# A change to a kernel

A Trainium2 kernel in raw Bass. Each change is traced through the code before it is run; then its result is given, and at the end why.

## The inputs

From the reference program:

~~~python
kernel_name = 'mk_cond_resid_d4_seqx_r2_8e0f27'
~~~

The reference program's inputs, by name, type and shape:

~~~text
x: float32 [4, 1024, 512]
cond_1024: float32 [4, 512]
L0_cond_Wx: float32 [512, 512]
L0_cond_Wh: float32 [512, 512]
L0_cond_b: float32 [512]
L1_cond_conv_b: float32 [512]
L1_cond_Wp: float32 [512, 128]
L1_cond_bp: float32 [128]
L1_cond_Ws: float32 [512, 64]
L1_cond_bs: float32 [64]
L1_cond_A_log: float32 [64]
L1_cond_dt_log: float32 [64]
L1_cond_Wo: float32 [64, 512]
L1_cond_bo: float32 [512]
L2_cond_Wx: float32 [512, 2048]
L2_cond_Wh: float32 [512, 2048]
L2_cond_b: float32 [2048]
L3_cond_base_layer: float32 [512, 512]
L3_cond_w1: float32 [512, 512]
L3_cond_b1: float32 [512]
L3_cond_w2: float32 [512, 8192]
L3_cond_b2: float32 [8192]
L3_cond_ln_g: float32 [512]
L3_cond_ln_b: float32 [512]
~~~

## The kernel

This version passes the check below. Parts that the changes do not touch are left out, as marked.

~~~python
import numpy as np
import concourse.bass as bass
from concourse import mybir
from contextlib import ExitStack
F32 = mybir.dt.float32
F16 = mybir.dt.float16
U32 = mybir.dt.uint32
ALU = mybir.AluOpType
ACT = mybir.ActivationFunctionType
AX = mybir.AxisListType
RMAX = bass.bass_isa.ReduceOp.max
P = 128
NB, T, D = 4, 1024, 512
CT = 32
NCH = T // CT
TOK = NB * CT
KB = D // P
QC = 32
NQ = P // QC
G = 4
GB = G * KB
NS = 64
TAPS = 4
RANK = 8
LN_EPS = 1e-5
H_SCALE = 4096.0
R_SCALE = 8192.0
NH = 2
HB = KB // NH
HG = G * HB
HW = HG * QC
RW = KB * QC
LO = 16
XS = 2 * LO
PIECES = [(a, a + 4) for a in range(0, CT, 4)]
W2C = 2048
W2G = 2 * D * RANK // W2C
W2N = W2G * KB
WQ = W2C // NQ
DP = WQ // RANK
W2BUFS = 3
VROWS = 56
XT_STEP = 4
HALO_STEP = 14
OUT_STEPS = [5, 11, 28, 29]
OUT_FREE_STEP = 8
SSM_MMS = [("u", TAPS - 1, b) for b in range(KB)] + [(c, k, b) for c in "BC" for k in range(TAPS) for b in range(KB)]
SSM_CUTS = [0, 9, 18, 27, 36]
EXP_STEP = 2
SERIES_STEP = 3
CT_STEP = 5
L0_STEPS = [6, 7, 8, 10]
X1_STEP = 6
WO_STEP = 9
X2_STEP = 10
HOLD_STEPS = [30, 31]
HS = CT * NB // 2
HT = HS // 2
LOG1P = (1.9999999998028126, 0.66666679307440023, 0.39998690902876916, 0.28620722106320493, 0.21393250697162652, 0.24413067815745709)
ARRIVE_STEP = 20
L2_STEP = 12
W1_STEP = 1
GELU_STEP = 2
W2_STEPS = [5 + -(-5 * q // 4) for q in range(W2N)]
LMAX_STEP = 5
LMAX_W = 1024
LMAX_N = KB * G * D // LMAX_W
LSCALE_STEP = LMAX_STEP + LMAX_N
LSPLIT_STEP = LSCALE_STEP + 3
H0_STEPS = [LSPLIT_STEP + G * (k + 1) for k in range(KB)]
WPK_STEP = 3
CB_STEP = 9
SSM_PREP_STEP = CT - 1
LAYER_STEP = CT
FIRST_HOLD = 6
def chunk_work(i):
    return dict(rnn=0 <= i < NCH, l0=i >= 0 and i + 1 < NCH, l0_after=i >= 0 and i + 2 < NCH, mid=1 <= i <= NCH,
                lstm=2 <= i <= NCH + 1, out=3 <= i <= NCH + 2)
FIRST_FULL, LAST_FULL = 4, NCH - 3
assert (LAST_FULL + 1 - FIRST_FULL) % 2 == 0
HEAD = list(range(0, FIRST_FULL))
TAIL = list(range(LAST_FULL + 1, NCH + 3))
def resid_stack_kernel(nc, x, cond, l0_Wx, l0_Wh, l0_b, conv_b, Wp, bp, Ws, bs, A_log, dt_log, Wo, bo,
                       l2_Wx, l2_Wh, l2_b, base, w1, b1, w2, b2, ln_g, ln_b, out):
    ctx = ExitStack()
    with ctx:
        def sb(name, shape, dt=F32):
            return ctx.enter_context(nc.sbuf_tensor(name, shape, dt))
        def pb(name):
            return ctx.enter_context(nc.psum_tensor(name, [P, 512], F32))
        def sem(name):
            return ctx.enter_context(nc.semaphore(name))
        stage = sb("stage", [P, 3 * 2048])
        def reuse(at):
            return stage[:, at * KB * TOK:(at + 1) * KB * TOK]
# ... lines 96 to 101 left out
        layer = sb("layer_plus_2I", [P, NB, KB, D])
        vrow = sb("vector_rows", [VROWS, P])
        nrow = sb("state_rows", [5, NS])
        b2r = sb("b2_rows", [W2G * NQ, WQ])
        vecT = sb("vectors", [P, VROWS])
        nvec = sb("state_vectors", [P, 5])
        condT = vecT[:, 0:KB * NB].rearrange("p (n k) -> p k n", k=KB)
        b_rnn, b_lstm, b_conv, b_out, b1T, ln_gT, ln_bT = [vecT[:, a:a + w] for a, w in
            ((16, KB), (20, GB), (36, KB), (40, KB), (44, KB), (48, KB), (52, KB))]
# ... lines 111 to 120 left out
        ident = sb("ident", [P, P])
# ... lines 122 to 129 left out
        def hidden(v):
            return v.rearrange("p (b t n) -> p b t n", b=KB, t=CT)
        HALO = TAPS - 1
# ... lines 133 to 159 left out
        spw = sb("softplus_work", [P, 9, 2])
        whl32 = wxl
        xl_flat = [t[:, :, :, :].rearrange("p t g n -> p (t g n)") for t in xl]
        w1s = xl_flat[1].rearrange("p (k n) -> p k n", k=KB)
        w2s = [layer[:, q, :, :].rearrange("p k d -> p (k d)") for q in range(W2BUFS)]
        whr32 = layer[:, W2BUFS - 1, :, :]
        xw = xl_flat[0].rearrange("p (e r a d) -> p e r a d", e=2, r=RANK, d=DP)
        xab = sb("x_a", [RANK, NB, D])
        xbb = xl_flat[1][0:RANK, :].rearrange("p (n d) -> p n d", n=NB)
        baseI = layer[:, NB - 1, :, :]
        crow, lnc, lnq = [t[0:NB, :, :, :].rearrange("p b t n -> p (b t n)") for t in (x2, x2s[0], x3s[0])]
        stat = sb("ln_stat", [NB, 8])
        aeT = sb("aeT", [P, KB, QC])
        hmT = sb("hmT", [P, KB, QC])
        hm_arg = sb("hm_arg", [P, KB, QC])
        psL0, psL1, psR, psOut, psX, psS, psA, psB = [pb(n) for n in
            ("ps_lstm0", "ps_lstm1", "ps_rnn", "ps_out", "ps_x", "ps_ssm", "ps_lstm_in_a", "ps_lstm_in_b")]
        psL = (psL0, psL1)
        arg_r = psR[:, RW:RW + KB * NB].rearrange("p (g n) -> p g n", n=NB)
        arg = [psL0[:, HW + h * HG * NB:HW + (h + 1) * HG * NB].rearrange("p (g n) -> p g n", n=NB) for h in range(NH)]
        psI = (psA, psB)
        d_rnnw, d_rnnx, d_x0, d_rows, d_crow, d_lstmw, d_w1, d_wx, d_ssm, d_xab, d_base, d_b2 = [sem(n) for n in
            ("d_rnnw", "d_rnnx", "d_x0", "d_rows", "d_crow", "d_lstmw", "d_w1", "d_wx", "d_ssm", "d_xab", "d_base", "d_b2")]
        d_w2 = [sem(f"d_w2_{q}") for q in range(W2BUFS)]
        q_id, q_vec, q_cleared = [sem(n) for n in ("q_id", "vec_chain", "cleared")]
        (rows_mm, x0_mm, x0_t, xr0_mm, rmax, rmax_all, r_scaled, r_hi, r_split, rnn_h0_mm, ln_var, ln_std, ln_rows, ln_mm, ln_t,
         w1_mm, hm_t, hm_ready, w2_mm, xw_ready, lmax_s, lmax_all, l_scaled, l_src, l_hi, l_split, lstm_h0_mm, ab_exp,
         ssm_consts, layer_mm, layer_ready, wpk_ready, cb_mm, cb_ready, lmax_row, lmax_top) = [sem(n) for n in (
            "rows_mm", "x0_mm", "x0_ready", "xr0_mm", "rnn_max", "rnn_max_all", "rnn_scaled", "rnn_hi", "rnn_split", "rnn_h0_mm",
            "ln_var", "ln_std", "ln_rows", "ln_mm", "ln_ready", "w1_mm", "hm_arg_ready", "hm_ready", "w2_mm", "xw_ready", "lstm_max",
            "lstm_max_all", "lstm_scaled", "lstm_src", "lstm_hi", "lstm_split", "lstm_h0_mm", "ab_exp", "ssm_consts",
            "layer_mm", "layer_ready", "wpk_ready", "cb_mm", "cb_ready", "lstm_max_row", "lstm_max_top")]
        arrive = sem("engines_arrived")
# ... lines 193 to 206 left out
        def rows(w):
            return w.rearrange("(k p) n -> p k n", p=P)
        def pipeline(eng, body):
            for i in range(NCH + 3):
                body(i, i % 2, i, chunk_work(i), chunk_work(i - 1))
        def next_chunk(eng, name):
            eng.wait_ge(go[name], 1)
            eng.sem_clear(go[name])
        @block.sync
        def _(sp):
            x_v = x.rearrange("n (i t) d -> i n t d", t=CT)
            out_v = out.rearrange("n (i t) d -> i n t d", t=CT)
            def load_w2(q):
                g, k = q // KB, q % KB
                sp.dma_start(w2s[q % W2BUFS], w2[P * k:P * (k + 1), W2C * g:W2C * (g + 1)]).then_inc(d_w2[q % W2BUFS], 16)
            sp.dma_start(xrow[:, :], x_v[0]).then_inc(d_x0, 16)
            sp.dma_start(whr32, rows(l0_Wh)).then_inc(d_rnnw, 16)
            sp.dma_start(wxr[:, :, :], rows(l0_Wx)).then_inc(d_rnnx, 16)
            sp.wait_ge(d_rows, 16 * 12)
            sp.dma_start(w1s, rows(w1)).then_inc(d_w1, 16)
            sp.dma_start(wp[:, :, :], rows(Wp)).then_inc(d_ssm, 16)
            sp.dma_start(ws[:, :, :], rows(Ws)).then_inc(d_ssm, 16)
            for h in range(2):
                sp.dma_start(wo2[NS * h:NS * (h + 1), :], Wo[:, :]).then_inc(d_ssm, 16)
            sp.dma_start(whl32[:, :, :], rows(l2_Wh)).then_inc(d_lstmw, 16)
            for q in range(W2BUFS - 1):
                load_w2(q)
            def body(i, par, known, w, p):
                S, S_last = sets[par], sets[1 - par]
                if known == 1:
                    sp.wait_ge(l_split, NH * KB * G)
                    sp.wait_ge(lstm_h0_mm, KB)
                    sp.dma_start(wxl[:, :, :], rows(l2_Wx)).then_inc(d_wx, 16)
                if w["l0_after"]:
                    sp.wait_ge(S["xT_mm"], 1)
                    sp.dma_start(xrow[:, :], x_v[i + 2]).then_inc(S["next_x_arrived"], 16)
                if known == 0:
                    sp.wait_ge(r_split, KB)
                    sp.wait_ge(rnn_h0_mm, 1)
                    for q in range(W2BUFS - 1, W2N):
                        if q >= W2BUFS:
                            sp.wait_ge(w2_mm, q - W2BUFS + 1)
                        load_w2(q)
                    sp.dma_start(baseI, rows(base)).then_inc(d_base, 16)
                    sp.wait_ge(w1_mm, 1)
                    for e, dst in ((0, xab[:, :, :]), (1, xbb)):
                        sp.wait_ge(xw_ready, W2G // 2 * (e + 1))
                        for q in range(NQ):
                            for n in range(NB):
                                sp.dma_start(dst[:, n, :].rearrange("r (a q d) -> r a q d", q=NQ, d=DP)[:, :, q, :],
                                             xw[QC * q + n:QC * q + n + 1, e, :, :, :]).then_inc(d_xab, 16)
                if p["out"]:
                    sp.wait_ge(S_last["out_stored"], 16 * NB)
                sp.wait_ge(arrive, 4)
                sp.sem_clear(set_range[1 - par])
                sp.sem_clear(arrive)
                for e in go.values():
                    sp.sem_inc(e, 1)
                if w["out"]:
                    sp.wait_ge(S["out_ready"], 1)
                    for n in range(NB):
                        sp.dma_start(out_v[i - 3, n], orow[CT * n:CT * (n + 1), :]).then_inc(S["out_stored"], 16)
# ... lines 269 to 271 left out
        def _(pool):
# ... lines 273 to 281 left out
            def body(_i, par, known, w, p):
                S, S_last = sets[par], sets[1 - par]
                n = [0]
                def step(ins):
                    n[0] += 1
                    ins.then_inc(S["pool_done"], 1)
                    pool.wait_ge(S["pool_done"], n[0])
                Q = nc.gpsimd
                def fill(s):
                    for h in range(NH):
                        if s >= 2:
                            pool.wait_ge(S[f"lstm_summed{h}"], s - 1)
                        elif p["lstm"]:
                            pool.wait_ge(S_last[f"lstm_summed{h}"], CT - 1 + s)
                        Q.tensor_copy(tr[h][s % 2][:, :, XS:XS + NB],
                                      xl[par][:, s, h * HG:(h + 1) * HG, :]).then_inc(S[f"lstm_in_ready{h}"], 1)
                def fill_rnn(s):
                    if s >= 2:
                        pool.wait_ge(S["rnn_summed"], s - 1)
                    else:
                        if p["rnn"]:
                            pool.wait_ge(S_last["rnn_summed"], CT - 1 + s)
                        if s == 0 and p["l0"]:
                            pool.wait_ge(S_last["l0_ready"], KB)
                        if s == 0 and known == 0:
                            pool.wait_ge(x0_t, 1 + KB)
                    Q.tensor_copy(tr_r[s % 2][:, :, XS:XS + NB], xr[par][:, :, s, :]).then_inc(S["rnn_x_filled"], 1)
                def x1_piece(a, z, par=par, S=S):
                    pool.wait_ge(S["rnn_tanh"], z)
                    Q.tensor_tensor(x1T[par][:, :, HALO + a:HALO + z, :], xT[par][:, :, a:z, :], hr[:, :, a:z, :], ALU.add
                                    ).then_inc(S["x1_ready"], 1)
                def x3_piece(a, z, par=par, S=S):
                    for h in range(NH):
                        pool.wait_ge(S[f"lstm_h_ready{h}"], z)
                    Q.tensor_tensor(x3s[par][:, :, a:z, :], x2s[par][:, :, a:z, :], hl[:, :, a:z, :], ALU.add
                                    ).then_inc(S["x3_ready"], 1)
# ... lines 318 to 329 left out
                for s in range(CT):
# ... lines 331 to 333 left out
                        fill_rnn(s + 2)
                    if s == ARRIVE_STEP:
                        pool.sem_inc(arrive, 1)
                    if w["rnn"] and w["mid"] and s == HALO_STEP:
                        pool.wait_ge(S_last["x1_ready"], len(PIECES))
                        step(Q.tensor_copy(x1T[par][:, :, 0:HALO, :], x1T[1 - par][:, :, CT:CT + HALO, :]))
                    for a, z in PIECES:
                        if w["rnn"] and s == z:
                            if w["lstm"]:
                                pool.wait_ge(S["lstm_mm0"], s + 1)
                            x1_piece(a, z)
                        if w["lstm"] and s == z + 1:
                            pool.wait_ge(S["lstm_mm0"], s + 1)
                            x3_piece(a, z)
                next_chunk(pool, "pool")
            pipeline(pool, body)
        @block.scalar
        def _(act):
# ... lines 352 to 356 left out
            act.dma_start(vrow[36:40, :], row(conv_b, P)).then_inc(d_rows, 16)
            act.dma_start(vrow[40:44, :], row(bo, P)).then_inc(d_rows, 16)
            act.dma_start(vrow[44:48, :], row(b1, P)).then_inc(d_rows, 16)
            act.dma_start(vrow[48:52, :], row(ln_g, P)).then_inc(d_rows, 16)
            act.dma_start(vrow[52:56, :], row(ln_b, P)).then_inc(d_rows, 16)
            act.dma_start(nrow[0:2, :], row(bp, NS)).then_inc(d_rows, 16)
            act.dma_start(nrow[2:3, :], row(bs, NS)).then_inc(d_rows, 16)
            act.dma_start(nrow[3:4, :], row(A_log, NS)).then_inc(d_rows, 16)
            act.dma_start(nrow[4:5, :], row(dt_log, NS)).then_inc(d_rows, 16)
            act.dma_start(b2r[:, :], row(b2, WQ)).then_inc(d_b2, 16)
            act.wait_ge(ln_var, 1)
            nc.scalar.activation(stat[:, 3:4], stat[:, 2:3], ACT.Sqrt).then_inc(ln_std, 1)
            act.wait_ge(x0_mm, 1)
            nc.scalar.activation(xT[0].rearrange("p b t n -> p b n t"),
                                 psX[:, :].rearrange("p (b n t) -> p b n t", b=KB, n=NB), ACT.Identity).then_inc(x0_t, 1)
            act.dma_start(xrow[:, :], x.rearrange("n (i t) d -> i n t d", t=CT)[1]).then_inc(x_arrived, 16)
            nc.scalar.activation(stat[:, 6:7], stat[:, 2:3], ACT.Tanh).then_inc(ln_std, 1)
            act.wait_ge(r_scaled, 1)
            for k in range(KB):
# ... lines 376 to 386 left out
            A = nc.scalar
            def body(_i, par, known, w, p):
                S, S_last = sets[par], sets[1 - par]
                def hidden_layer():
                    act.wait_ge(hm_t, 1)
                    for m in range(KB):
                        A.activation(hmT[:, m, 0:NB], hm_arg[:, m, 0:NB], ACT.Gelu, bias=b1T[:, m:m + 1]).then_inc(hm_ready, 1)
                def low_rank_rows(g):
                    act.wait_ge(w2_mm, KB * (g + 1))
                    A.activation(xw[:, g // (W2G // 2), :, g % (W2G // 2), :],
                                 (psB, psOut)[g % 2][:, 0:WQ].rearrange("p (d r) -> p r d", r=RANK), ACT.Copy).then_inc(xw_ready, 1)
                def lstm_weights(u):
                    k, g = u // G, u % G
                    src = whl32[:, k, g * D:(g + 1) * D]
                    if u == 0:
                        act.wait_ge(l_scaled, 1)
                    A.activation(src, src, ACT.Identity, scale=lgate[:, g // (G - 1):g // (G - 1) + 1]).then_inc(l_src, 1)
                    act.wait_ge(l_src, u + 1)
                    for h in range(NH):
                        A.activation(whl[:, k, h, 0, :, g * HB * QC:(g + 1) * HB * QC].rearrange("p j (b c) -> p j b c", b=HB),
                                     src.rearrange("p (h b j c) -> p h j b c", h=NH, b=HB, j=NQ)[:, h], ACT.Copy).then_inc(l_hi, 1)
                def gates(h, s):
                    act.wait_ge(S[f"lstm_summed{h}"], s + 1)
                    A.activation(gate[h][:, 0:G, :].rearrange("p g q -> p (g q)"), psL0[:, HW + h * HG * NB:HW + (h + 1) * HG * NB],
                                 ACT.Tanh, scale=gate_scale).then_inc(S[f"lstm_gated{h}"], 1)
                def out_gate(h, s):
                    act.wait_ge(S[f"lstm_gated{h}"], s + 1)
                    A.activation(o_s[h][:, :], gate[h][:, 2, :], ACT.Copy, scale=H_SCALE, bias=H_SCALE)
                def tanh_cell(h, s):
                    act.wait_ge(S[f"lstm_cell{h}"], s + 1)
                    A.activation(tc[h][:, :], cell[h], ACT.Tanh, scale=0.5).then_inc(S[f"lstm_tanhc{h}"], 1)
                for s in range(CT):
# ... lines 419 to 425 left out
                    if s == 0 and p["rnn"]:
                        act.wait_ge(S_last["x1_ready"], len(PIECES))
                    if w["rnn"]:
                        act.wait_ge(S["rnn_summed"], s + 1)
                        A.activation(hr[:, :, s, :], arg_r, ACT.Tanh, scale=rnn_scale).then_inc(S["rnn_tanh"], 1)
                    if s == ARRIVE_STEP:
                        act.sem_inc(arrive, 1)
                    if known == 0:
                        if s == GELU_STEP:
                            hidden_layer()
                        if s in W2_STEPS and W2_STEPS.index(s) % KB == KB - 1:
                            low_rank_rows(W2_STEPS.index(s) // KB)
                        if LSPLIT_STEP <= s < LSPLIT_STEP + KB * G:
                            lstm_weights(s - LSPLIT_STEP)
                        if WPK_STEP <= s < WPK_STEP + TAPS * KB // 2:
                            if s == WPK_STEP:
                                act.wait_ge(d_ssm, 16 * 4)
                            for u in range(2 * (s - WPK_STEP), 2 * (s - WPK_STEP + 1)):
                                k, b = u // KB, u % KB
                                A.activation(wpk[:, k, b, :], wp[:, b, :], ACT.Copy, scale=condT[:, b, k:k + 1]).then_inc(wpk_ready, 1)
                        if s == SSM_PREP_STEP - 1:
                            A.activation(spw[:, 0, :], ab, ACT.Abs).then_inc(ab_exp, 1)
                            act.wait_ge(ab_exp, 1)
                            A.activation(spw[:, 1, :], spw[:, 0, :], ACT.Exp, scale=-1.0).then_inc(ab_exp, 1)
                            act.reg_load(gate_scale, unscale[0:1, 1:2].bitcast(U32))
                    if w["l0"]:
                        if s == XT_STEP + 1:
                            act.wait_ge(S["xT_mm"], 1)
# ... lines 454 to 500 left out
        def _(vec):
            n = [0]
            def prep(ins, wait=True):
                n[0] += 1
                ins.then_inc(q_vec, 1)
                if wait:
                    vec.wait_ge(q_vec, n[0])
            V = nc.vector
            CLEAR = [hrs[:, :, :], hls[:, :, :], cell[0], cell[1], st0[:, :], x1T[0][:, :, :, :], psL0[:, :], psL1[:, :], psR[:, :],
# ... lines 510 to 523 left out
            def scales(e, hs):
                prep(V.tensor_scalar(wpow[:, e:e + 1], wmaxa[:, e:e + 1], 1e-18, None, ALU.max))
                prep(V.tensor_scalar(wpow[:, e:e + 1].bitcast(U32), wpow[:, e:e + 1].bitcast(U32), 0x7F800000, None, ALU.bitwise_and))
                prep(V.tensor_scalar(wscale[:, e:e + 1].bitcast(U32), wpow[:, e:e + 1].bitcast(U32), 0x7F800000, None, ALU.bitwise_xor))
                prep(V.tensor_scalar(wscale[:, e:e + 1], wscale[:, e:e + 1], 4096.0, None, ALU.mult), wait=False)
                prep(V.tensor_scalar(unscale[:, e:e + 1], wpow[:, e:e + 1], 0.5 / 4096.0 / hs, None, ALU.mult))
# ... lines 530 to 547 left out
                    ins = V.scalar_tensor_tensor(out=lo[:, j], in0=src[:, j], scalar=wscale[:, 0:1], in1=hi[:, j],
                                                 op0=ALU.mult, op1=ALU.subtract)
                ins.then_inc(r_split, 1)
            vec.wait_ge(ln_mm, 1)
            for k in range(KB):
                V.tensor_scalar(aeT[:, k, 0:NB], psS[:, 64 + NB * k:64 + NB * (k + 1)], ln_gT[:, k:k + 1], ln_bT[:, k:k + 1],
                                ALU.mult, ALU.add).then_inc(ln_t, 1)
            def prepare(r):
                if r == W1_STEP:
                    vec.wait_ge(w1_mm, 1)
                    V.transpose(hm_arg[:, :, :], psB[:, 0:RW].rearrange("p (g c) -> p g c", c=QC)).then_inc(hm_t, 1)
                if LMAX_STEP <= r < LMAX_STEP + LMAX_N:
                    u = r - LMAX_STEP
                    if u == 0:
                        vec.wait_ge(d_lstmw, 16)
                    prep(V.tensor_reduce(lmax[:, u:u + 1], whl32[:, :, :].rearrange("p k n -> p (k n)")[:, LMAX_W * u:LMAX_W * (u + 1)],
                                         AX.X, ALU.max, apply_absolute_value=True), wait=(u == LMAX_N - 1))
                    if u == LMAX_N - 1:
                        V.tensor_reduce(wmax[:, 1:2], lmax[:, :], AX.X, ALU.max).then_inc(lmax_s, 1)
# ... lines 567 to 615 left out
                        prep(V.tensor_scalar(decay1[:, :], decay1[:, :], -1.0, 1.0, ALU.mult, ALU.add))
                        prep(V.memset(decay[:, :], 1.0))
                        V.tensor_scalar(decay[:, :], decay[:, :], decay1[:, :], None, ALU.mult).then_inc(ssm_consts, 1)
                if r == LAYER_STEP:
                    vec.wait_ge(d_base, 16)
                    vec.wait_ge(q_id, 2)
                    for b in range(KB):
                        d = baseI[:, b, P * b:P * (b + 1)]
                        prep(V.scalar_tensor_tensor(out=d, in0=ident[:, :], scalar=2.0, in1=d, op0=ALU.mult, op1=ALU.add), wait=(b == KB - 1))
                if r > LAYER_STEP and (r - LAYER_STEP) % 2 == 1:
                    u = (r - LAYER_STEP) // 2
                    vec.wait_ge(layer_mm, u + 1)
                    V.tensor_tensor(layer[:, u // KB, u % KB, :], psOut[:, :], baseI[:, u % KB, :], ALU.add
                                    ).then_inc(layer_ready, 1)
            def body(_i, par, known, w, p):
                S, S_last = sets[par], sets[1 - par]
                n = [0]
                def mark(ins):
                    n[0] += 1
                    ins.then_inc(S["vec_done"], 1)
                    return n[0]
                def half(t, h):
                    return t[:, h * HB:(h + 1) * HB]
                def transpose(h, s):
                    if known == 2 and s == 0:
                        vec.wait_ge(lstm_h0_mm, KB)
                    vec.wait_ge(S[f"lstm_mm{h}"], s + 1)
                    return mark(V.transpose(tr[h][s % 2][:, :, 0:QC], psL[h][:, 0:HW].rearrange("p (g c) -> p g c", c=QC)))
                def reduce(h, s, at):
                    vec.wait_ge(S["vec_done"], at)
                    three = tr[h][s % 2][:, :, :].rearrange("p g (s n) -> p g s n", n=NB)[:, :, 0:XS // NB + 1:LO // NB, :]
                    V.tensor_reduce(arg[h], three.rearrange("p g s n -> p g n s"), AX.X, ALU.add
                                    ).then_inc(S[f"lstm_summed{h}"], 1)
                def products(h, s):
                    vec.wait_ge(S[f"lstm_gated{h}"], s + 1)
                    return mark(V.scalar_tensor_tensor(out=prod[h][:, :, :], in0=gate[h][:, 0:2, :], scalar=1.0,
                                                       in1=gate[h][:, G - 1:G + 1, :], op0=ALU.add, op1=ALU.mult))
                def new_cell(h, at):
                    vec.wait_ge(S["vec_done"], at)
                    V.scalar_tensor_tensor(out=cell[h], in0=prod[h][:, 1, :], scalar=0.5, in1=prod[h][:, 0, :],
                                           op0=ALU.mult, op1=ALU.add).then_inc(S[f"lstm_cell{h}"], 1)
                def next_x_filled(h, s):
                    if s + 1 < CT:
                        vec.wait_ge(S[f"lstm_in_ready{h}"], s + 2)
                def tanh_done(h, s):
                    vec.wait_ge(S[f"lstm_tanhc{h}"], s + 1)
                o3 = [t[:, :].rearrange("p (b n) -> p b n", b=HB) for t in o_s]
                t3 = [t[:, :].rearrange("p (b n) -> p b n", b=HB) for t in tc]
                def h_part(h, s):
                    return mark(V.tensor_tensor(half(hl, h)[:, :, s, :], o3[h], t3[h], ALU.mult))
                def hi_part(h):
                    return mark(V.tensor_tensor(half(hls, h)[:, :, 0:NB], o3[h], t3[h], ALU.mult))
                def lo_part(h, s, at):
                    vec.wait_ge(S["vec_done"], at)
                    V.tensor_tensor(half(hls, h)[:, :, LO:LO + NB], half(hl, h)[:, :, s, :], half(hls, h)[:, :, 0:NB], ALU.subtract
                                    ).then_inc(S[f"lstm_h_ready{h}"], 1)
# ... lines 672 to 718 left out
                def series(out_, in_, c, x_):
                    vec.wait_ge(S["vec_done"], m_p[0])
                    m_p[0] = mark(V.scalar_tensor_tensor(out=out_, in0=in_, scalar=c, in1=x_, op0=ALU.add, op1=ALU.mult))
                def scan(j):
                    dv = drive.rearrange("p (t n) -> p t n", n=2)
                    return mark(V.tensor_tensor_scan(states[:, :, j], decay[:, :], dv[:, :, j], st0[:, j:j + 1], ALU.mult, ALU.add))
                m_den, m_q, m_p = [0], [0], [0]
                def transpose_rnn(s):
                    if known == 0 and s == 0:
                        vec.wait_ge(rnn_h0_mm, 1)
                    vec.wait_ge(S["rnn_x_filled"], s + 1)
                    vec.wait_ge(S["rnn_mm"], s + 1)
                    return mark(V.transpose(tr_r[s % 2][:, :, 0:QC], psR[:, 0:RW].rearrange("p (g c) -> p g c", c=QC)))
                def reduce_rnn(s, at):
                    vec.wait_ge(S["vec_done"], at)
                    three = tr_r[s % 2][:, :, :].rearrange("p g (s n) -> p g s n", n=NB)[:, :, 0:XS // NB + 1:LO // NB, :]
                    V.tensor_reduce(arg_r, three.rearrange("p g s n -> p g n s"), AX.X, ALU.add).then_inc(S["rnn_summed"], 1)
                def rnn_hi(S_, s):
                    vec.wait_ge(S_["rnn_tanh"], s + 1)
                    V.tensor_scalar(hrs[:, :, 0:NB], hr[:, :, s, :], R_SCALE, None, ALU.mult).then_inc(S_["rnn_h_hi"], 1)
                def rnn_lo(S_, s):
                    vec.wait_ge(S_["rnn_h_hi"], s + 1)
                    V.scalar_tensor_tensor(out=hrs[:, :, LO:LO + NB], in0=hr[:, :, s, :], scalar=R_SCALE, in1=hrs[:, :, 0:NB],
                                           op0=ALU.mult, op1=ALU.subtract).then_inc(S_["rnn_h_ready"], 1)
# ... lines 743 to 793 left out
        def _(pe):
            mm = nc.tensor.matmul
            def hold(n, bank=psS):
                for _ in range(n):
                    mm(bank[:, 3 * TOK:4 * TOK], ident[:, :], ident[:, :], start=True, stop=True)
# ... lines 799 to 818 left out
            for k in range(KB):
                last = mm(psS[:, 64 + NB * k:64 + NB * (k + 1)], lnc[:, P * k:P * (k + 1)], ident[0:NB, 0:NB], start=True, stop=True)
            last.then_inc(ln_mm, 1)
            def light(r):
                s = r % CT
                if r < CT:
                    return (r > 0 and s not in (XT_STEP, CB_STEP) and r not in W2_STEPS and r not in H0_STEPS
                            and s not in L0_STEPS)
                return s == X2_STEP + 1
            def prepare(r):
                if r == W1_STEP:
                    pe.wait_ge(d_w1, 16)
                    pe.wait_ge(ln_t, KB)
                    pe.wait_ge(x0_t, 1 + KB)
                    for k in range(KB):
                        for j in range(NQ):
                            last = mm(psB[QC * j:QC * (j + 1), 0:RW], aeT[:, k, :], w1s[:, k, :].rearrange("p (b j c) -> p j b c", j=NQ, c=QC)[:, j],
                                      start=(k == 0), stop=(k == KB - 1), tile_position=(0, QC * j))
                    last.then_inc(w1_mm, 1)
                if r in W2_STEPS:
                    q = W2_STEPS.index(r)
                    g, k = q // KB, q % KB
                    if q == 0:
                        pe.wait_ge(hm_ready, KB)
                        pe.wait_ge(d_b2, 16)
                    if k == 0 and g >= 2:
                        pe.wait_ge(xw_ready, g - 1)
                    pe.wait_ge(d_w2[q % W2BUFS], 16 * (q // W2BUFS + 1))
                    out_ = (psB, psOut)[g % 2]
                    for c in range(NQ):
                        last = mm(out_[QC * c:QC * (c + 1), 0:WQ], hmT[:, k, :], w2s[q % W2BUFS][:, WQ * c:WQ * (c + 1)],
                                  start=(k == 0), stop=False, tile_position=(0, QC * c))
                    if k == KB - 1:
                        for c in range(NQ):
                            pick = ident[0:W2G * NQ, g * NQ + c:g * NQ + c + 1].to_broadcast([W2G * NQ, QC])
                            last = mm(out_[QC * c:QC * (c + 1), 0:WQ], pick, b2r[:, :], start=False, stop=True, tile_position=(0, QC * c))
                    last.then_inc(w2_mm, 1)
                if r == CB_STEP:
                    pe.wait_ge(d_ssm, 16 * 4)
# ... lines 858 to 869 left out
                if r in H0_STEPS:
                    k = H0_STEPS.index(r)
                    if k == 0:
                        pe.wait_ge(cb_ready, 1)
                        pe.wait_ge(l_scaled, 1)
                    pe.wait_ge(l_src, G * (k + 1))
                    w5 = whl32[:, k, :].rearrange("p (g h b j c) -> p h j g b c", g=G, h=NH, b=HB, j=NQ)
                    for h in range(NH):
                        for j in range(NQ):
                            last = mm(psL[h][QC * j:QC * j + LO + NB, 0:HW], cond_l[:, k, :], w5[:, h, j],
                                      start=(k == 0), stop=(k == KB - 1), tile_position=(0, QC * j))
                    last.then_inc(lstm_h0_mm, 1)
                if r >= LAYER_STEP and (r - LAYER_STEP) % 2 == 0:
                    u = (r - LAYER_STEP) // 2
                    if u == 0:
                        pe.wait_ge(d_xab, 16 * 2 * NQ * NB)
                        pe.wait_ge(xw_ready, W2G)
                    if u >= 1:
                        pe.wait_ge(layer_ready, u)
                    w_ = xab[:, u // KB, P * (u % KB):P * (u % KB + 1)]
                    mm(psOut[:, :], w_, xbb[:, u // KB, :], start=True, stop=True).then_inc(layer_mm, 1)
            def body(_i, par, known, w, p):
                S, S_last = sets[par], sets[1 - par]
                for s in range(CT):
# ... lines 894 to 899 left out
                        def products(h, k, parts=(0, 1)):
                            for e in parts:
                                for j in range(NQ):
                                    ins = mm(psL[h][QC * j:QC * j + LO + NB, 0:HW], hls[:, k, :], whl[:, k, h, e, j, :],
                                             start=(k == 0 and e == 0), stop=(k == KB - 1 and e == 1), tile_position=(0, QC * j))
                            return ins
# ... lines 906 to 941 left out
                                                  start=(k == 0 and e == 0), stop=(k == KB - 1 and e == 1), tile_position=(0, QC * j))
                            last.then_inc(S["rnn_mm"], 1)
                    if known in (0, 1):
                        prepare(CT * known + s)
                    if w["out"] and s in OUT_STEPS:
                        k = OUT_STEPS.index(s)
                        if k == 0:
                            pe.wait_ge(S_last["x3_ready"], len(PIECES))
                            if known == 3:
                                pe.wait_ge(layer_ready, NB * KB)
                            if p["out"]:
                                pe.wait_ge(S_last["out_ready"], 1)
                        for n in range(NB):
# ... lines 955 to 966 left out
                    if w["mid"] and s < len(SSM_CUTS) - 1:
# ... lines 968 to 973 left out
                        for q in range(SSM_CUTS[s], SSM_CUTS[s + 1]):
# ... lines 975 to 977 left out
                            for h in range(2):
                                o_ = dict(u=psS[NS * h:NS * (h + 1), HS:2 * HS], B=psS[NS * h:NS * (h + 1), 0:HS],
                                          C=psB[NS * h:NS * (h + 1), 0:HS])[c]
# ... lines 981 to 1031 left out
def x_transpose(mm, xrow, psX, ident, b):
    w_ = xrow[:, P * b:P * (b + 1)]
    return mm(psX[:, TOK * b:TOK * (b + 1)], w_, ident[:, :], start=True, stop=True)
def rnn_in(mm, wxr, xT, psI, m, k):
    w_ = wxr[:, k, P * m:P * (m + 1)]
    return mm(psI[:, TOK * m:TOK * (m + 1)], w_, xT[:, k, :, :].rearrange("p t n -> p (t n)"),
              start=(k == 0), stop=(k == KB - 1))
N_CLEAR = 13
_INS = ['x', 'cond_1024', 'L0_cond_Wx', 'L0_cond_Wh', 'L0_cond_b', 'L1_cond_conv_b', 'L1_cond_Wp', 'L1_cond_bp',
# ... lines 1041 to 1043 left out
def kernel(**inputs):
# ... lines 1045 to 1048 left out
    for name in _INS:
        a = np.ascontiguousarray(inputs[name])
        arrays[f"in_{name}"] = a
        args.append(nc.dram_tensor(f"in_{name}", a.shape, mybir.dt.from_np(a.dtype), kind="ExternalInput").ap())
    out = nc.dram_tensor("out_0", (NB, T, D), F32, kind="ExternalOutput").ap()
# ... lines 1054 to 1057 left out
~~~

## The check

Each version is built for the chip and then run in the instruction-level simulator with its race detector on. The run must end, and the outputs must be finite and agree with the reference within bounds. A version can fail by a data race, a semaphore race, a deadlock, NaN or inf, wrong values, a read of memory that it has not written, or a refusal by the build. The simulator fills memory that was never written with NaN and refuses most reads of bytes that still belong to an earlier tile. The race detector takes semaphore waits and drains, with what follows from them, as order. Queue order serves between TensorE's matmuls and transposes, except in the row-tile case below; on another engine it does not order a compute instruction's write after an earlier compute instruction's read, whatever the distance. It also counts as data races, when nothing orders them, two engines on one PSUM bank and 32-partition quadrant, reads included; two matmuls from different row tiles of one tiling mode into one bank and quadrant; and two Pool instructions in which different Q7 cores both read or both write the same 16 partitions, the cores being counted from each operand's start partition. A wait on an engine's compute instruction covers its earlier compute instructions. Most reads of SBUF or PSUM bytes last written under another tensor's name are refused, padding included.

## Change 1, to the kernel above

~~~diff
--- before.py
+++ after.py
@@ -59,20 +59,27 @@
 LOG1P = (1.9999999998028126, 0.66666679307440023, 0.39998690902876916, 0.28620722106320493, 0.21393250697162652, 0.24413067815745709)
 ARRIVE_STEP = 20
 L2_STEP = 12
-W1_STEP = 1
-GELU_STEP = 2
-W2_STEPS = [5 + -(-5 * q // 4) for q in range(W2N)]
-LMAX_STEP = 5
+W1_STEP = 9
+GELU_STEP = 10
+W2_STEPS = [11, 12, 13, 14, 15, 16, 17, 18, 19, 20, 21, 23, 24, 25, 27, 28]
+LMAX_STEP = 7
 LMAX_W = 1024
 LMAX_N = KB * G * D // LMAX_W
 LSCALE_STEP = LMAX_STEP + LMAX_N
 LSPLIT_STEP = LSCALE_STEP + 3
 H0_STEPS = [LSPLIT_STEP + G * (k + 1) for k in range(KB)]
 WPK_STEP = 3
-CB_STEP = 9
-SSM_PREP_STEP = CT - 1
-LAYER_STEP = CT
+CB_STEP = 5
+AB_EXP_STEP = 1
+SSM_PREP_STEP = AB_EXP_STEP + 1
+EXP_TABLE_STEP = GELU_STEP + 2
+GATE_SCALE_STEP = CT - 2
+BASE_STEP = CT + 4
+LAYER_STEPS = [CT + s for s in [5, 10, 11, 11] + list(range(12, 28)) + [28] * 3 + [29] * 3 + [30] * 3 + [31] * 3]
+LAYER_W = D // 2
+LAYER_ALT = 6
 FIRST_HOLD = 6
+assert len(LAYER_STEPS) == NB * KB * D // LAYER_W and len(W2_STEPS) == W2N
 def chunk_work(i):
     return dict(rnn=0 <= i < NCH, l0=i >= 0 and i + 1 < NCH, l0_after=i >= 0 and i + 2 < NCH, mid=1 <= i <= NCH,
                 lstm=2 <= i <= NCH + 1, out=3 <= i <= NCH + 2)
@@ -102,7 +109,6 @@
         layer = sb("layer_plus_2I", [P, NB, KB, D])
         vrow = sb("vector_rows", [VROWS, P])
         nrow = sb("state_rows", [5, NS])
-        b2r = sb("b2_rows", [W2G * NQ, WQ])
         vecT = sb("vectors", [P, VROWS])
         nvec = sb("state_vectors", [P, 5])
         condT = vecT[:, 0:KB * NB].rearrange("p (n k) -> p k n", k=KB)
@@ -165,6 +171,7 @@
         whr32 = layer[:, W2BUFS - 1, :, :]
         xw = xl_flat[0].rearrange("p (e r a d) -> p e r a d", e=2, r=RANK, d=DP)
         xab = sb("x_a", [RANK, NB, D])
+        b2q = xl_flat[1].rearrange("p (g n) -> p g n", g=W2G)
         xbb = xl_flat[1][0:RANK, :].rearrange("p (n d) -> p n d", n=NB)
         baseI = layer[:, NB - 1, :, :]
         crow, lnc, lnq = [t[0:NB, :, :, :].rearrange("p b t n -> p (b t n)") for t in (x2, x2s[0], x3s[0])]
@@ -178,15 +185,17 @@
         arg_r = psR[:, RW:RW + KB * NB].rearrange("p (g n) -> p g n", n=NB)
         arg = [psL0[:, HW + h * HG * NB:HW + (h + 1) * HG * NB].rearrange("p (g n) -> p g n", n=NB) for h in range(NH)]
         psI = (psA, psB)
+        def layer_bank(v):
+            return psX if v >= LAYER_ALT and v % 2 else psOut
         d_rnnw, d_rnnx, d_x0, d_rows, d_crow, d_lstmw, d_w1, d_wx, d_ssm, d_xab, d_base, d_b2 = [sem(n) for n in
             ("d_rnnw", "d_rnnx", "d_x0", "d_rows", "d_crow", "d_lstmw", "d_w1", "d_wx", "d_ssm", "d_xab", "d_base", "d_b2")]
         d_w2 = [sem(f"d_w2_{q}") for q in range(W2BUFS)]
         q_id, q_vec, q_cleared = [sem(n) for n in ("q_id", "vec_chain", "cleared")]
         (rows_mm, x0_mm, x0_t, xr0_mm, rmax, rmax_all, r_scaled, r_hi, r_split, rnn_h0_mm, ln_var, ln_std, ln_rows, ln_mm, ln_t,
-         w1_mm, hm_t, hm_ready, w2_mm, xw_ready, lmax_s, lmax_all, l_scaled, l_src, l_hi, l_split, lstm_h0_mm, ab_exp,
+         w1_mm, hm_t, hm_ready, w2_mm, xw_raw, xw_ready, lmax_s, lmax_all, l_scaled, l_src, l_hi, l_split, lstm_h0_mm, ab_exp,
          ssm_consts, layer_mm, layer_ready, wpk_ready, cb_mm, cb_ready, lmax_row, lmax_top) = [sem(n) for n in (
             "rows_mm", "x0_mm", "x0_ready", "xr0_mm", "rnn_max", "rnn_max_all", "rnn_scaled", "rnn_hi", "rnn_split", "rnn_h0_mm",
-            "ln_var", "ln_std", "ln_rows", "ln_mm", "ln_ready", "w1_mm", "hm_arg_ready", "hm_ready", "w2_mm", "xw_ready", "lstm_max",
+            "ln_var", "ln_std", "ln_rows", "ln_mm", "ln_ready", "w1_mm", "hm_arg_ready", "hm_ready", "w2_mm", "xw_raw", "xw_ready", "lstm_max",
             "lstm_max_all", "lstm_scaled", "lstm_src", "lstm_hi", "lstm_split", "lstm_h0_mm", "ab_exp", "ssm_consts",
             "layer_mm", "layer_ready", "wpk_ready", "cb_mm", "cb_ready", "lstm_max_row", "lstm_max_top")]
         arrive = sem("engines_arrived")
@@ -223,12 +232,12 @@
             sp.dma_start(whr32, rows(l0_Wh)).then_inc(d_rnnw, 16)
             sp.dma_start(wxr[:, :, :], rows(l0_Wx)).then_inc(d_rnnx, 16)
             sp.wait_ge(d_rows, 16 * 12)
-            sp.dma_start(w1s, rows(w1)).then_inc(d_w1, 16)
             sp.dma_start(wp[:, :, :], rows(Wp)).then_inc(d_ssm, 16)
             sp.dma_start(ws[:, :, :], rows(Ws)).then_inc(d_ssm, 16)
             for h in range(2):
                 sp.dma_start(wo2[NS * h:NS * (h + 1), :], Wo[:, :]).then_inc(d_ssm, 16)
             sp.dma_start(whl32[:, :, :], rows(l2_Wh)).then_inc(d_lstmw, 16)
+            sp.dma_start(w1s, rows(w1)).then_inc(d_w1, 16)
             for q in range(W2BUFS - 1):
                 load_w2(q)
             def body(i, par, known, w, p):
@@ -243,12 +252,15 @@
                 if known == 0:
                     sp.wait_ge(r_split, KB)
                     sp.wait_ge(rnn_h0_mm, 1)
+                    sp.wait_ge(w1_mm, 1)
+                    for q in range(NQ):
+                        sp.dma_start(b2q[QC * q:QC * q + NB, :, :],
+                                     b2.rearrange("(g q n) -> q g n", q=NQ, n=WQ)[q:q + 1].to_broadcast([NB, W2G, WQ])).then_inc(d_b2, 16)
                     for q in range(W2BUFS - 1, W2N):
                         if q >= W2BUFS:
                             sp.wait_ge(w2_mm, q - W2BUFS + 1)
                         load_w2(q)
                     sp.dma_start(baseI, rows(base)).then_inc(d_base, 16)
-                    sp.wait_ge(w1_mm, 1)
                     for e, dst in ((0, xab[:, :, :]), (1, xbb)):
                         sp.wait_ge(xw_ready, W2G // 2 * (e + 1))
                         for q in range(NQ):
@@ -334,6 +346,13 @@
                         fill_rnn(s + 2)
                     if s == ARRIVE_STEP:
                         pool.sem_inc(arrive, 1)
+                    if known == 0 and s in W2_STEPS and W2_STEPS.index(s) % KB == KB - 1:
+                        g = W2_STEPS.index(s) // KB
+                        own = xw[:, g // (W2G // 2), :, g % (W2G // 2), :]
+                        if g == 0:
+                            pool.wait_ge(d_b2, 16 * NQ)
+                        pool.wait_ge(xw_raw, g + 1)
+                        Q.tensor_tensor(own, own, b2q[:, g, :].rearrange("p (d r) -> p r d", r=RANK), ALU.add).then_inc(xw_ready, 1)
                     if w["rnn"] and w["mid"] and s == HALO_STEP:
                         pool.wait_ge(S_last["x1_ready"], len(PIECES))
                         step(Q.tensor_copy(x1T[par][:, :, 0:HALO, :], x1T[1 - par][:, :, CT:CT + HALO, :]))
@@ -363,7 +382,6 @@
             act.dma_start(nrow[2:3, :], row(bs, NS)).then_inc(d_rows, 16)
             act.dma_start(nrow[3:4, :], row(A_log, NS)).then_inc(d_rows, 16)
             act.dma_start(nrow[4:5, :], row(dt_log, NS)).then_inc(d_rows, 16)
-            act.dma_start(b2r[:, :], row(b2, WQ)).then_inc(d_b2, 16)
             act.wait_ge(ln_var, 1)
             nc.scalar.activation(stat[:, 3:4], stat[:, 2:3], ACT.Sqrt).then_inc(ln_std, 1)
             act.wait_ge(x0_mm, 1)
@@ -394,7 +412,7 @@
                 def low_rank_rows(g):
                     act.wait_ge(w2_mm, KB * (g + 1))
                     A.activation(xw[:, g // (W2G // 2), :, g % (W2G // 2), :],
-                                 (psB, psOut)[g % 2][:, 0:WQ].rearrange("p (d r) -> p r d", r=RANK), ACT.Copy).then_inc(xw_ready, 1)
+                                 (psB, psOut)[g % 2][:, 0:WQ].rearrange("p (d r) -> p r d", r=RANK), ACT.Copy).then_inc(xw_raw, 1)
                 def lstm_weights(u):
                     k, g = u // G, u % G
                     src = whl32[:, k, g * D:(g + 1) * D]
@@ -430,23 +448,26 @@
                         A.activation(hr[:, :, s, :], arg_r, ACT.Tanh, scale=rnn_scale).then_inc(S["rnn_tanh"], 1)
                     if s == ARRIVE_STEP:
                         act.sem_inc(arrive, 1)
+                    if known in (0, 1) and LSPLIT_STEP <= CT * known + s < LSPLIT_STEP + KB * G:
+                        lstm_weights(CT * known + s - LSPLIT_STEP)
                     if known == 0:
                         if s == GELU_STEP:
                             hidden_layer()
                         if s in W2_STEPS and W2_STEPS.index(s) % KB == KB - 1:
                             low_rank_rows(W2_STEPS.index(s) // KB)
-                        if LSPLIT_STEP <= s < LSPLIT_STEP + KB * G:
-                            lstm_weights(s - LSPLIT_STEP)
                         if WPK_STEP <= s < WPK_STEP + TAPS * KB // 2:
                             if s == WPK_STEP:
                                 act.wait_ge(d_ssm, 16 * 4)
                             for u in range(2 * (s - WPK_STEP), 2 * (s - WPK_STEP + 1)):
                                 k, b = u // KB, u % KB
                                 A.activation(wpk[:, k, b, :], wp[:, b, :], ACT.Copy, scale=condT[:, b, k:k + 1]).then_inc(wpk_ready, 1)
-                        if s == SSM_PREP_STEP - 1:
+                        if s == AB_EXP_STEP:
                             A.activation(spw[:, 0, :], ab, ACT.Abs).then_inc(ab_exp, 1)
                             act.wait_ge(ab_exp, 1)
                             A.activation(spw[:, 1, :], spw[:, 0, :], ACT.Exp, scale=-1.0).then_inc(ab_exp, 1)
+                        if s == EXP_TABLE_STEP:
+                            A.activation(spw[:, 8, :], spw[:, 0, :], ACT.Exp, scale=-1.0)
+                        if s == GATE_SCALE_STEP:
                             act.reg_load(gate_scale, unscale[0:1, 1:2].bitcast(U32))
                     if w["l0"]:
                         if s == XT_STEP + 1:
@@ -548,11 +569,12 @@
                     ins = V.scalar_tensor_tensor(out=lo[:, j], in0=src[:, j], scalar=wscale[:, 0:1], in1=hi[:, j],
                                                  op0=ALU.mult, op1=ALU.subtract)
                 ins.then_inc(r_split, 1)
-            vec.wait_ge(ln_mm, 1)
-            for k in range(KB):
-                V.tensor_scalar(aeT[:, k, 0:NB], psS[:, 64 + NB * k:64 + NB * (k + 1)], ln_gT[:, k:k + 1], ln_bT[:, k:k + 1],
-                                ALU.mult, ALU.add).then_inc(ln_t, 1)
             def prepare(r):
+                if r == 0:
+                    vec.wait_ge(ln_mm, 1)
+                    for k in range(KB):
+                        V.tensor_scalar(aeT[:, k, 0:NB], psS[:, 64 + NB * k:64 + NB * (k + 1)], ln_gT[:, k:k + 1], ln_bT[:, k:k + 1],
+                                        ALU.mult, ALU.add).then_inc(ln_t, 1)
                 if r == W1_STEP:
                     vec.wait_ge(w1_mm, 1)
                     V.transpose(hm_arg[:, :, :], psB[:, 0:RW].rearrange("p (g c) -> p g c", c=QC)).then_inc(hm_t, 1)
@@ -616,16 +638,16 @@
                         prep(V.tensor_scalar(decay1[:, :], decay1[:, :], -1.0, 1.0, ALU.mult, ALU.add))
                         prep(V.memset(decay[:, :], 1.0))
                         V.tensor_scalar(decay[:, :], decay[:, :], decay1[:, :], None, ALU.mult).then_inc(ssm_consts, 1)
-                if r == LAYER_STEP:
+                if r == BASE_STEP:
                     vec.wait_ge(d_base, 16)
                     vec.wait_ge(q_id, 2)
                     for b in range(KB):
                         d = baseI[:, b, P * b:P * (b + 1)]
                         prep(V.scalar_tensor_tensor(out=d, in0=ident[:, :], scalar=2.0, in1=d, op0=ALU.mult, op1=ALU.add), wait=(b == KB - 1))
-                if r > LAYER_STEP and (r - LAYER_STEP) % 2 == 1:
-                    u = (r - LAYER_STEP) // 2
-                    vec.wait_ge(layer_mm, u + 1)
-                    V.tensor_tensor(layer[:, u // KB, u % KB, :], psOut[:, :], baseI[:, u % KB, :], ALU.add
+                for v in [v for v, at in enumerate(LAYER_STEPS) if at == r]:
+                    u, own = v // 2, slice(LAYER_W * (v % 2), LAYER_W * (v % 2 + 1))
+                    vec.wait_ge(layer_mm, v + 1)
+                    V.tensor_tensor(layer[:, u // KB, u % KB, own], layer_bank(v)[:, 0:LAYER_W], baseI[:, u % KB, own], ALU.add
                                     ).then_inc(layer_ready, 1)
             def body(_i, par, known, w, p):
                 S, S_last = sets[par], sets[1 - par]
@@ -825,7 +847,9 @@
                     return (r > 0 and s not in (XT_STEP, CB_STEP) and r not in W2_STEPS and r not in H0_STEPS
                             and s not in L0_STEPS)
                 return s == X2_STEP + 1
-            def prepare(r):
+            def prepare(r, S):
+                if r == 1:
+                    pe.wait_ge(ln_t, KB)
                 if r == W1_STEP:
                     pe.wait_ge(d_w1, 16)
                     pe.wait_ge(ln_t, KB)
@@ -840,18 +864,13 @@
                     g, k = q // KB, q % KB
                     if q == 0:
                         pe.wait_ge(hm_ready, KB)
-                        pe.wait_ge(d_b2, 16)
                     if k == 0 and g >= 2:
-                        pe.wait_ge(xw_ready, g - 1)
+                        pe.wait_ge(xw_raw, g - 1)
                     pe.wait_ge(d_w2[q % W2BUFS], 16 * (q // W2BUFS + 1))
                     out_ = (psB, psOut)[g % 2]
                     for c in range(NQ):
                         last = mm(out_[QC * c:QC * (c + 1), 0:WQ], hmT[:, k, :], w2s[q % W2BUFS][:, WQ * c:WQ * (c + 1)],
-                                  start=(k == 0), stop=False, tile_position=(0, QC * c))
-                    if k == KB - 1:
-                        for c in range(NQ):
-                            pick = ident[0:W2G * NQ, g * NQ + c:g * NQ + c + 1].to_broadcast([W2G * NQ, QC])
-                            last = mm(out_[QC * c:QC * (c + 1), 0:WQ], pick, b2r[:, :], start=False, stop=True, tile_position=(0, QC * c))
+                                  start=(k == 0), stop=(k == KB - 1), tile_position=(0, QC * c))
                     last.then_inc(w2_mm, 1)
                 if r == CB_STEP:
                     pe.wait_ge(d_ssm, 16 * 4)
@@ -879,15 +898,17 @@
                             last = mm(psL[h][QC * j:QC * j + LO + NB, 0:HW], cond_l[:, k, :], w5[:, h, j],
                                       start=(k == 0), stop=(k == KB - 1), tile_position=(0, QC * j))
                     last.then_inc(lstm_h0_mm, 1)
-                if r >= LAYER_STEP and (r - LAYER_STEP) % 2 == 0:
-                    u = (r - LAYER_STEP) // 2
-                    if u == 0:
+                for v in [v for v, at in enumerate(LAYER_STEPS) if at == r]:
+                    u, own = v // 2, slice(LAYER_W * (v % 2), LAYER_W * (v % 2 + 1))
+                    if v == 0:
                         pe.wait_ge(d_xab, 16 * 2 * NQ * NB)
-                        pe.wait_ge(xw_ready, W2G)
-                    if u >= 1:
-                        pe.wait_ge(layer_ready, u)
+                        pe.wait_ge(xw_raw, W2G)
+                    if v == LAYER_ALT + 1:
+                        pe.wait_ge(S["x2_ready"], KB)
+                    if v >= 1:
+                        pe.wait_ge(layer_ready, v - 1 if v > LAYER_ALT else v)
                     w_ = xab[:, u // KB, P * (u % KB):P * (u % KB + 1)]
-                    mm(psOut[:, :], w_, xbb[:, u // KB, :], start=True, stop=True).then_inc(layer_mm, 1)
+                    mm(layer_bank(v)[:, 0:LAYER_W], w_, xbb[:, u // KB, own], start=True, stop=True).then_inc(layer_mm, 1)
             def body(_i, par, known, w, p):
                 S, S_last = sets[par], sets[1 - par]
                 for s in range(CT):
@@ -942,13 +963,13 @@
                                                   start=(k == 0 and e == 0), stop=(k == KB - 1 and e == 1), tile_position=(0, QC * j))
                             last.then_inc(S["rnn_mm"], 1)
                     if known in (0, 1):
-                        prepare(CT * known + s)
+                        prepare(CT * known + s, S)
                     if w["out"] and s in OUT_STEPS:
                         k = OUT_STEPS.index(s)
                         if k == 0:
                             pe.wait_ge(S_last["x3_ready"], len(PIECES))
                             if known == 3:
-                                pe.wait_ge(layer_ready, NB * KB)
+                                pe.wait_ge(layer_ready, len(LAYER_STEPS))
                             if p["out"]:
                                 pe.wait_ge(S_last["out_ready"], 1)
                         for n in range(NB):
~~~

### Trace

1. Inventory of the hunks, in the diff's order.
 - Constants: W1 1→9, GELU 2→10, W2_STEPS 11..28, LMAX 5→7 (LSCALE 15, LSPLIT 18, H0_STEPS 22, 26, 30, 34), CB 9→5, SSM prep 31→2, LAYER_STEPS r = 37..63.
 - `b2r` is removed; `b2q`, a view of `xl_flat[1]`, is added.
 - `layer_bank` (psOut/psX) and semaphore `xw_raw` are added.
 - SP: `w1s` is loaded later; four b2 DMAs follow a `w1_mm` wait.
 - Pool: adds b2q into `xw`, increments `xw_ready`.
 - ACT: b2 DMA removed; `low_rank_rows` increments `xw_raw`; `lstm_weights` runs into chunk 1; Exp and `reg_load` steps are separated.
 - VectorE: LayerNorm output moves to `prepare(0)`; base at 36; half-width layer adds.
 - PE: `ln_t` wait at r = 1, bias matmul removed, half-width layer matmuls, final count `len(LAYER_STEPS)`.

2. Counts. `LAYER_STEPS` has 4 + 16 + 12 = 32 entries; NB·KB·D/LAYER_W = 4·4·512/256 = 32. W2_STEPS has 11 (11..21) + 3 (23..25) + 2 (27, 28) = 16 = W2N. Both asserts hold. The `known == 3` wait for 32 matches 32 `layer_ready` increments.

3. b2q shapes. `xl_flat[1]` viewed as `p (k n)` with KB by 512 has 2048 columns, so g = 4 gives [P, 4, 512]. b2 has 8192 values, `(g q n) -> q g n` with q = 4, n = 512; one q broadcast is [4, 4, 512], matching `b2q[QC*q:QC*q+NB]`. The removed matmul took row g·NQ + c for partitions QC·c, the same mapping. Values agree.

4. Are all bytes that Pool reads written? Pool reads 128 partitions; the DMAs write 0-3, 32-35, 64-67, 96-99. The other partitions hold w1, loaded into all of `w1s`, a view of the same tensor. They are finite, and only rows `QC*q+n`, n < 4, are copied out. Closed.

5. Is b2q written over w1 too early? SP has `sp.wait_ge(w1_mm, 1)` first, on the last W1 matmul. Is it read too early? Pool waits `d_b2` 64, all four DMAs complete. `xbb` overlaps b2q on partitions 0-3: its DMAs follow `xw_ready >= 4`, now raised by the Pool adds, so g = 3 has been read. `xw` g = 0,1 are copied after `xw_ready >= 2`. Ordered.

6. Pool legality. `own` and the rearranged b2q are [P, 8, 64], SBUF only. Pool waits `xw_raw >= g+1`, so ACT's write has landed. All start at partition 0, so cores keep their own partitions.

7. SP progress. Could the earlier `w1_mm` wait starve PE? W1 runs at r = 9 and needs `d_w1`, issued in the preamble. Loads 0 and 1 are also there; load 2 follows W1 and is needed at r = 13. Load 3 waits `w2_mm >= 1` (r = 11) and is needed at 14; load 15 waits for 13, which is r = 25. The last Pool add is at step 28; SP then copies and reaches `arrive`, raised at step 20. No cycle.

8. W1/W2 banks. W1 writes psB at 9; VectorE transposes it and raises `hm_t`, ACT raises `hm_ready`, and q = 0 at step 11 waits `hm_ready`. Group 2 (step 19) waits `xw_raw >= 1`, the ACT read of psB at step 14; group 3 (24) waits 2, the read at 18. The start flag is at k = 0 and stop at k = 3. L0's bank is left out; the earlier schedule held a psB group open across steps 5..9 amid L0 steps 7 and 8, which points to another bank.

9. LayerNorm read. VectorE now reads psS[:, 64:80] in `prepare(0)`, against PE holds on psS. `light(0)` is false, `light(1)` true. The added `pe.wait_ge(ln_t, KB)` at r = 1 orders any psS write issued after that `prepare`. The line calling `hold` is left out; if it stands before `prepare(1)`, the order would hang on where VectorE calls `prepare`.

10. SSM prep. ACT at step 1 reads `ab` after `rnn_summed >= 2`, covering VectorE's earlier work; `ab`'s writer is left out. VectorE's use at r = 2 is left out too, but `ab_exp` is raised at step 1. The Exp at 12 writes spw[:,8], after `rnn_summed >= 13`, which covers VectorE's step 2.
 `reg_load` stays at step 30 (formerly SSM_PREP−1 = 30), well after the scales.

11. CB at step 5. Its body is left out. H0's first `cb_ready` wait suggests it protects psL. Waiting for all `wpk_ready` at 5 would hang, but at 9 it would have hung as well, since wpk ends at step 10. So no such wait is there.

12. LSTM split over the chunk border. u = 0..15 run at r = 18..33; the ACT condition covers known 1. H0 k = 3 at r = 34 waits `l_src >= 16`, done at 33. SP in chunk 1 waits `l_split` and `lstm_h0_mm >= 4` before overwriting whl32 by `wxl`. LSTM begins in chunk 2, so psL stays H0's. SP's delay ends near step 2, before its `arrive`.

13. Layer phase. v = 0 at r = 37 waits `d_xab` 512 (all copies, hence Pool) and `xw_raw` 4 (psOut read). v = 1..6 wait for v adds, all psOut. v = 7 (r = 47, psX) waits `layer_ready >= 6` and `x2_ready >= 4`; v = 8 waits 7, so v = 6 has been read; v = 9 waits 8, so psX's v = 7 has been read. v = 31 waits 30. A bank is never rewritten before its read.

14. Same-step pairs. v = 3 at r = 43 needs the add of v = 2 in VectorE's `prepare(43)`; at r = 60, v = 22 needs v = 20. VectorE's call position is left out; a cycle needs VectorE to wait, earlier in that step, for a PE instruction issued after PE's `prepare`. The printed lines show none.

15. psX after the layer. The chunk-2 transpose at step 4 follows PE waits on VectorE's recurrent results, later than r = 63's adds. baseI: `prep` at 36 waits for its last write, and n = 3 is written in place only at v = 24..31, element on element. xl[0] is reused from L2_STEP 12 of chunk 1, after PE's `d_xab` wait.

16. Forecast. No printed line yields a fault. The riskiest new access is the psX half-bank, closed by `x2_ready` and `layer_ready`; the b2q/xbb overlap is closed by `xw_ready` from Pool. What remains is the unseen position of holds and of VectorE's `prepare`. A pass is the likeliest outcome.

Verdict before the run: it passes the check (chance of passing: 75 in 100).

### Result

The version passed the check. It also gave the right result on a Trainium2 chip.

## Why change 1 passed

A near version failed with a data race:

~~~text
PsumBankConflict: PSUM bank conflict (core 0): PE WRITE(ps_ssm) and the earlier DVE READ(ps_ssm) both use PSUM bank 5, partitions 0-31, and nothing orders them: the earlier instruction is DVE instruction #57 and engine PE is only synchronized with DVE instructions through #53.
[cut]
~~~

From that version to this one:

~~~diff
--- before.py
+++ after.py
@@ -849,4 +849,6 @@
                 return s == X2_STEP + 1
             def prepare(r, S):
+                if r == 1:
+                    pe.wait_ge(ln_t, KB)
                 if r == W1_STEP:
                     pe.wait_ge(d_w1, 16)
~~~

The place that could most easily break is the LayerNorm read. The change moves the four `V.tensor_scalar(aeT[:, k, 0:NB], psS[...])` reads from VectorE's preamble into `prepare(0)`, and moves `W1_STEP` from 1 to 9. Before, the `pe.wait_ge(ln_t, KB)` in the W1 block met PE at r = 1, ahead of the later psS writes. With W1 at 9 that wait alone comes late, while `light(1)` is already true and `hold` writes `bank=psS` by default.

The added `if r == 1: pe.wait_ge(ln_t, KB)` restores the early order: all four reads increment `ln_t`, and KB is 4.

The near version differs only in lacking these two lines. Its message has a PE write of `ps_ssm` meeting DVE read #57, with PE synchronized only through #53. The gap of four fits the four reads, so #57 is likely the last of them; the PE write is likely a `hold` matmul, whose call is not printed.

Rule, from the message and the PSUM skill page: two engines in one bank and quadrant need order even at different columns, here 64:80 against 384:512 if the write is a `hold` matmul. The page reports a collision error and wrong data on trn2; no chip run of the near version is shown.

The trace in hindsight. The forecast was right. Step 9 decided it: it named the moved psS read, the holds and the added `ln_t` wait. The result settles its open doubt about where the hold and VectorE's `prepare` stand, and step 14's about the same-step pairs.

Step 7 is false in "load 15 waits for 13, which is r = 25": the thirteenth increment is q = 12, and `W2_STEPS[12]` is 24. Load 15 is needed at 28, so progress still holds.

Step 5 is false in "`xbb` overlaps b2q on partitions 0-3": RANK is 8, so `xbb` covers partitions 0-7 of the bytes that Pool reads through `b2q`, and only the b2 rows among them are 0-3. The `xw_ready` wait covers all eight, so its conclusion stands.

Step 8 (L0's bank), step 10 (`ab`'s writer, the step-2 VectorE use), step 11 (`cb_ready`'s purpose) and steps 9 and 14 rested partly on left-out lines. Step 16 ranked the psX half-bank as riskiest; the near run shows the psS read was a real one.

To carry over. When a PSUM read by VectorE is moved later and the step holding PE's wait for it is moved too, check that PE still waits for that read before its next write to the same bank and quadrant, filler matmuls at other columns included.
